# A change to a kernel

A Trainium2 kernel in raw Bass for eight cores. Each change is traced through the code before it is run; then its result is given, and at the end why.

## The inputs

From the reference program:

~~~python
kernel_name = 'mk_seq_preln_d1_jaxref_1024_75665b'
def setup_inputs(seed: int = 0):
    np.random.seed(seed)
    _w = jnp.asarray
    def _L0_attn_setup():
        import jax, jax.numpy as jnp
        import numpy as np
        HEADS = 16
        NUM_CHUNKS = 8
        key = jax.random.key(seed)
        ks = jax.random.split(key, 6)
        B, T, C = (4, 4096, 1024)
        s = 1.0 / np.sqrt(C)
        x = jax.random.normal(ks[0], (B, T, C), jnp.float32)
        Wqkv = jax.random.normal(ks[1], (3 * C, C), jnp.float32) * s
        Wout = jax.random.normal(ks[2], (C, C), jnp.float32) * s
        bout = jnp.zeros((C,), jnp.float32)
        Wl1 = jax.random.normal(ks[3], (64, 1), jnp.float32)
        bl1 = jnp.zeros((64,), jnp.float32)
        Wl2 = jax.random.normal(ks[4], (HEADS, 64), jnp.float32) * 0.125
        bl2 = jnp.zeros((HEADS,), jnp.float32)
        return dict(x=x, Wqkv=Wqkv, Wout=Wout, bout=bout, Wl1=Wl1, bl1=bl1, Wl2=Wl2, bl2=bl2)
    _L0_attn_in = _L0_attn_setup()
    def _L0_ffn_setup():
        import jax, jax.numpy as jnp
        import numpy as np
        HIDDEN_SIZE = 1024
        NUM_EXPERTS = 8
        MOE_INTERMEDIATE_SIZE = 1408
        NUM_EXPERTS_PER_TOK = 2
        SHARED_EXPERT_INTERMEDIATE_SIZE = 2816
        B, T = (2, 1024)
        W_SCALE = 0.02
        key = jax.random.key(seed)
        ks = jax.random.split(key, 8)
        H, E, I, SI = (HIDDEN_SIZE, NUM_EXPERTS, MOE_INTERMEDIATE_SIZE, SHARED_EXPERT_INTERMEDIATE_SIZE)
        return {'x': jax.random.normal(ks[0], (B, T, H), jnp.float32), 'gate_w': jax.random.normal(ks[1], (E, H), jnp.float32) * W_SCALE, 'experts_gate_up': jax.random.normal(ks[2], (E, 2 * I, H), jnp.float32) * W_SCALE, 'experts_down': jax.random.normal(ks[3], (E, H, I), jnp.float32) * W_SCALE, 'shared_gate_w': jax.random.normal(ks[4], (SI, H), jnp.float32) * W_SCALE, 'shared_up_w': jax.random.normal(ks[5], (SI, H), jnp.float32) * W_SCALE, 'shared_down_w': jax.random.normal(ks[6], (H, SI), jnp.float32) * W_SCALE, 'shared_expert_gate_w': jax.random.normal(ks[7], (1, H), jnp.float32) * W_SCALE}
    _L0_ffn_in = _L0_ffn_setup()
    _d = {
        "L0_attn_x": _L0_attn_in["x"],
        "L0_attn_Wqkv": _L0_attn_in["Wqkv"],
        "L0_attn_Wout": _L0_attn_in["Wout"],
        "L0_attn_bout": _L0_attn_in["bout"],
        "L0_attn_Wl1": _L0_attn_in["Wl1"],
        "L0_attn_bl1": _L0_attn_in["bl1"],
        "L0_attn_Wl2": _L0_attn_in["Wl2"],
        "L0_attn_bl2": _L0_attn_in["bl2"],
        "L0_ffn_gate_w": _L0_ffn_in["gate_w"],
        "L0_ffn_experts_gate_up": _L0_ffn_in["experts_gate_up"],
        "L0_ffn_experts_down": _L0_ffn_in["experts_down"],
        "L0_ffn_shared_gate_w": _L0_ffn_in["shared_gate_w"],
        "L0_ffn_shared_up_w": _L0_ffn_in["shared_up_w"],
        "L0_ffn_shared_down_w": _L0_ffn_in["shared_down_w"],
        "L0_ffn_shared_expert_gate_w": _L0_ffn_in["shared_expert_gate_w"],
    }
    _x0 = _d["L0_attn_x"]
    _d["L0_attn_x"] = jax.random.normal(jax.random.fold_in(jax.random.key(seed), 1), (8, 2048, 1024), dtype=_x0.dtype)
    del _x0
    return _d
~~~

## The kernel

This version passes the check below. Parts that the changes do not touch are left out, as marked.

~~~python
import contextlib
import numpy as np
import concourse.bass as bass
import concourse.mybir as mybir
from concourse.bass_utils import run_bass_kernel_spmd
F32 = mybir.dt.float32
BF16 = mybir.dt.bfloat16
I32 = mybir.dt.int32
U32 = mybir.dt.uint32
AF = mybir.ActivationFunctionType
ALU = mybir.AluOpType
AX = mybir.AxisListType
T = 2048
C = 1024
KC = 8
NT = 16
NP = 8
NG = 32
E = 8
I_MOE = 1408
NE = 9
NCORE = 8
NBLK = 39
SPL = 21
NPIECE = (8192, 14336, 11264)
P1 = NPIECE[0]
P2 = NPIECE[0] + NPIECE[1]
ROW = sum(NPIECE)
NW = 768
OOB = 4095
CORDER = (1, 6, 2, 5, 3, 4)
B_HI = 0
B_XL = 0
B_XN = 6144
B_WQK = 8192
B_V = 24576
B_LO = 33792
B_WOUT = B_LO
B_BOUT = B_LO + P1
B_XR = B_BOUT + 2048
B_EX = B_XR + 8192
B_XN2 = B_LO + P2
B_XT32 = B_XN2 + 4096
B_ATN = B_XT32 + 4096
B_ATT2 = B_ATN + 1024
B_XNT2 = 67584
B_WV = B_XNT2 + 8192
B_SCR = 83968
S_ATT = 0
S_XNT = 6144
S_QK = 14336
S_SQ = 17408
B_END = B_SCR + 19968
K_DE = 0
K_K128 = 8
K_BI = 23
K_LE = 62
K_ROWM = 126
K_GE = 127
K_G39 = 135
K_NT = 143
K_PT = 144
N_CST = 146
def build_nc():
    nc = bass.Bass("TRN2", target_bir_lowering=False)
    d_x = nc.dram_tensor("x", [T, C], F32, kind="ExternalInput")
    d_wqk = nc.dram_tensor("wqk", [128, 16384], F32, kind="ExternalInput")
    d_wv = nc.dram_tensor("wv", [128, 8192], F32, kind="ExternalInput")
    d_wout = nc.dram_tensor("wout", [128, 8192], F32, kind="ExternalInput")
    d_ffnw = [nc.dram_tensor(f"ffnw{q}", [NW, NPIECE[q]], F32, kind="ExternalInput")
              for q in range(3)]
    d_edw = nc.dram_tensor("edw", [256, ROW], F32, kind="ExternalInput")
    d_shw = nc.dram_tensor("shw", [256, ROW], F32, kind="ExternalInput")
    d_gw = nc.dram_tensor("gw", [128, KC * NE], F32, kind="ExternalInput")
    d_bout = nc.dram_tensor("boutp", [128, C], F32, kind="ExternalInput")
    d_idn = nc.dram_tensor("idn", [128, 128], F32, kind="ExternalInput")
    d_onesf = nc.dram_tensor("onesf", [128, 128], F32, kind="ExternalInput")
    d_ups = nc.dram_tensor("ups", [128, 128], F32, kind="ExternalInput")
    d_wl1t = nc.dram_tensor("wl1t", [1, 64], F32, kind="ExternalInput")
    d_bl1 = nc.dram_tensor("bl1c", [64, 1], F32, kind="ExternalInput")
    d_wl2t = nc.dram_tensor("wl2t", [65, 16], F32, kind="ExternalInput")
    d_cst = nc.dram_tensor("cst", [128, N_CST], F32, kind="ExternalInput")
    d_rows = nc.dram_tensor("rows0", [128, 16], I32, kind="ExternalInput")
    d_iota = nc.dram_tensor("iota0", [128, 128], F32, kind="ExternalInput")
    d_val = nc.dram_tensor("val0", [128, 192], F32, kind="ExternalInput")
    d_zero = nc.dram_tensor("zrows", [128, C], F32, kind="ExternalInput")
    d_out = nc.dram_tensor("out", [T + 128, C], F32, kind="ExternalOutput")
    d_wb = [nc.dram_tensor(f"wb{q}", [NW, NPIECE[q]], BF16) for q in range(2)] + [d_ffnw[2]]
    d_xn = nc.dram_tensor("xnd", [T + 128, C], BF16)
    BIG = nc.alloc_sbuf_tensor("big", [128, B_END], BF16)
    IDN32 = nc.alloc_sbuf_tensor("idn32", [128, 128], F32)
    ONESF = nc.alloc_sbuf_tensor("onesf_sb", [128, 128], BF16)
    IDB = nc.alloc_sbuf_tensor("idb", [128, 128], BF16)
    UPS = nc.alloc_sbuf_tensor("upss", [128, 128], BF16)
    GW = nc.alloc_sbuf_tensor("gwsb", [128, KC * NE], F32)
    LGA = nc.alloc_sbuf_tensor("lga", [128, NT * NE], F32)
    LCOL = nc.alloc_sbuf_tensor("lcols", [128, 256], F32)
    WL1T = nc.alloc_sbuf_tensor("wl1ts", [1, 64], F32)
    BL1 = nc.alloc_sbuf_tensor("bl1s", [64, 1], F32)
    WL2T = nc.alloc_sbuf_tensor("wl2ts", [65, 16], F32)
    ST1 = [nc.alloc_sbuf_tensor(f"sta{i}", [128, 18], F32) for i in range(2)]
    ST2 = [nc.alloc_sbuf_tensor(f"stb{i}", [128, 18], F32) for i in range(2)]
    MXB = [nc.alloc_sbuf_tensor(f"mxb{i}", [128, 4], F32) for i in range(2)]
    PRD = [nc.alloc_sbuf_tensor(f"prd{i}", [128, 2], F32) for i in range(2)]
    NEGB = [nc.alloc_sbuf_tensor(f"negb{i}", [128, 2], F32) for i in range(3)]
    RC = nc.alloc_sbuf_tensor("rcs", [128, 4], F32)
    PB = [nc.alloc_psum_tensor(f"pb{i}", [128, 512], F32) for i in range(8)]
    def bfv(off, n, p=128):
        return BIG[0:p, off:off + n]
    def f32v(off, nf, p=128):
        return BIG[0:p, off:off + 2 * nf].bitcast(F32)
    WQK = bfv(B_WQK, 16384)
    WV = bfv(B_WV, 8192)
    WOUT = bfv(B_WOUT, 8192)
    VB = [bfv(B_V + i * 4160, 4160) for i in range(2)]
    EXB = [bfv(B_EX + i * 1024, 1024) for i in range(4)]
    XL = [f32v(B_XL + i * 2048, 1024) for i in range(3)]
    XR = [f32v(B_XR + i * 2048, 1024) for i in range(4)]
    BOUT = f32v(B_BOUT, 1024)
    XN2 = [f32v(B_XN2 + i * 2048, 1024) for i in range(2)]
    XT32 = [f32v(B_XT32 + i * 2048, 1024) for i in range(2)]
    XN = [bfv(B_XN + i * 1024, 1024) for i in range(2)]
    ATN = [bfv(B_ATN + i * 512, 512) for i in range(2)]
    ATT = [bfv(B_SCR + S_ATT + i * 512, 512) for i in range(12)] + [
        bfv(B_ATT2 + i * 512, 512) for i in range(4)]
    XNT = [bfv(B_SCR + S_XNT + i * 4096, 4096) for i in range(2)]
    QR = [bfv(B_SCR + S_QK + i * 1024, 512) for i in range(3)]
    KR = [bfv(B_SCR + S_QK + i * 1024 + 512, 512) for i in range(3)]
    SQ = [bfv(B_SCR + S_SQ + i * 512, 512) for i in range(4)]
    XNT2 = [bfv(B_XNT2 + i * 4096, 4096) for i in range(4)]
    WS = bfv(0, B_XNT2)
    HI = B_HI
    LO = B_LO
    LOGP = f32v(B_XN2, 2048, 1)
    H1 = f32v(B_XN2 + 4096, 2048, 65)
    def sc(off, n, p=128):
        return BIG[0:p, B_SCR + off:B_SCR + off + n]
    def scf(off, nf, p=128):
        return BIG[0:p, B_SCR + off:B_SCR + off + 2 * nf].bitcast(F32)
    HR = [sc(i * 512, 512) for i in range(24)]
    SGB = [sc(12288, 512), sc(12800, 512)]
    XA = [f32v(B_XNT2 + i * 2048, 1024) for i in range(2)]
    f0 = 13312
    CST = scf(f0, N_CST)
    f0 += 2 * N_CST
    RT = []
# ... lines 147 to 150 left out
    TE = scf(f0, NBLK * 8)
# ... lines 152 to 162 left out
    EB = scf(f0, NBLK + 1)
    f0 += 80
    DE = scf(f0, NBLK + 1)
    f0 += 80
    WUP = sc(f0, 80).bitcast(U32)
    f0 += 80
    WDN = sc(f0, 80).bitcast(U32)
# ... lines 170 to 172 left out
    ROWSU = sc(f0, 32).bitcast(U32)
    ROWSI = sc(f0, 32).bitcast(I32)
    f0 += 32
    BLS = scf(f0, 32)
    f0 += 64
    SLS = scf(f0, 32)
# ... lines 179 to 181 left out
    VAL = sc(f0, 192)
    f0 += 192
    IOB = sc(f0, 128)
    f0 += 128
    IXU = sc(f0, 80).bitcast(U32)
    f0 += 80
    IXW = scf(f0, NBLK + 1)
    f0 += 80
    SELT = sc(f0, 128)
# ... lines 191 to 193 left out
    XG = [bfv(b1, 1024), bfv(b1 + 1024, 1024)] + [sc(i * 1024, 1024) for i in range(4)]
    XTB = [bfv(b1 + 2048, 1024), bfv(b1 + 3072, 1024)]
    HB = bfv(b2, I_MOE)
    HTB = bfv(b2 + 2048, I_MOE)
    YB = [f32v(b3, 1024), f32v(b3 + 2048, 1024), scf(4096, 1024), scf(6144, 1024)]
    OHS = [bfv(b1 + i * 1664, 512) for i in (0, 1)]
    OHB = [bfv(b1 + i * 1664 + 512, 4 * NBLK) for i in (0, 1)]
    TBR = [bfv(b1 + i * 1664 + 704, 24 * NBLK) for i in (0, 1)]
    def xa_of(t):
        return XA[t % 2] if t < 14 else YB[t - 14]
    def v3(ap, e=8):
        return ap.rearrange("p (t e) -> p t e", e=e)
    LG3 = v3(LGA[:], NE)
    KDE = CST[:, K_DE:K_DE + 8]
    K128 = CST[:, K_K128:K_K128 + 15]
    KBI = CST[:, K_BI:K_BI + NBLK]
    KLE = v3(CST[:, K_LE:K_LE + 64])
    KROWM = CST[:, K_ROWM:K_ROWM + 1]
    KGE = CST[:, K_GE:K_GE + 8]
    KG39 = CST[:, K_G39:K_G39 + 8]
    KNT = CST[:, K_NT:K_NT + 1]
    KPT = CST[:, K_PT:K_PT + 1]
    ORDER = [(0, 0), (0, 1), (0, 2)]
# ... lines 217 to 221 left out
    def slot(b):
        return ORDER[b][0]
    def nth(b):
        return ORDER[b][1]
    def blk(b):
        return nth(b) if slot(b) == 0 else NBLK - 1 - nth(b)
    def after(b):
        rest = [j for j in range(b + 1, NBLK) if slot(j) == slot(b)]
        return rest[0] if rest else None
    def may_need(b):
        j = blk(b)
        return range(1, min(j, 6) + 1) if slot(b) == 0 else range(max(1, j - 31), 7)
    def cols(c0, c1):
        n = -(-(c1 - c0) // 4096)
        w = (c1 - c0) // n
        return [(c0 + i * w, c0 + (i + 1) * w if i < n - 1 else c1) for i in range(n)]
    NPC = [len(cols(0, n)) for n in NPIECE]
    def xl_of(t):
        return XR[t] if t < 4 else XL[(t - 4) % 3]
    def i_c(tg, i):
        return tg * 22 + i
    def sh_base(i):
        return (HI, i) if i < 11 else (LO, i - 11)
    SLICES = [(k, q, c0, c1) for k in range(6) for q, c0, c1 in (
        (0, 0, 4096), (0, 4096, 8192), (1, 0, 3584), (1, 3584, 7168), (1, 7168, 10752),
        (1, 10752, 14336))]
    def gu_off(i, kc, up):
        q, r = i // 4, i % 4
        w = 512 if q < 2 else 384
        return q * 8192 + kc * 2 * w + up * w + r * 128
    def d_off(i):
        return NPIECE[0] + NPIECE[1] + i * 1024
# ... lines 254 to 263 left out
    def t_done(use):
        return ("xte", use[1] + 1) if use[0] == "x" else ("hte", use[1] * 3 + use[2] + 1)
    QC = ((0, 4), (4, 4), (8, 3))
    NSTEP = 36
    def at_step(t_):
        return 8 * (t_ // 4) - 8 + 2 * (t_ % 4) + (t_ < 8)
    SCHED = [("ls", 0), ("ls", 1), ("ln", 0), ("lx", 0), ("ls", 2), ("ln", 1), ("lx", 1),
# ... lines 271 to 321 left out
        SCHED.append(("step", g))
    for kind, lo, hi in (("lx", 0, NT), ("ln", 0, NT), ("ls", 0, NT)):
        assert [it[1] for it in SCHED if it[0] == kind] == list(range(lo, hi)), kind
    late = {}
    for i in range(8):
        late[i] = [("l2n", 11 + i), ("fx", 10 + i, 0), ("fx", 10 + i, 1), ("g", 9 + i)]
        late[i] = [it for it in late[i] if 0 <= it[1] < NT and it not in SCHED]
    for tg in range(4):
        for i in range(22):
            if tg == 0 and i < 4:
                SCHED += [("o", 12 + i, 0), ("o", 12 + i, 1), ("l2", 12 + i)]
            SCHED.append(("sc", tg, i))
            if i == 1 and tg:
                SCHED.append(("sd", tg - 1))
            if tg == 0:
                SCHED += late.get(i, [])
            for at, item in (((0, 8), "soft"), ((0, 12), "top2"), ((1, 4), "ranks"),
                             ((1, 6), "places"), ((1, 10), "steps")):
                if (tg, i) == at:
                    SCHED.append((item,))
# ... lines 342 to 351 left out
        (t_, hf) for t_ in range(NT) for hf in (0, 1)]
    a_uses, t7_uses = [], []
    for it in SCHED:
        k_ = it[0]
# ... lines 356 to 373 left out
    def o_bank(it):
        return PB[a_of[it] % 2] if it[1] < 12 else PB[4 + it[2]]
    def s_bank(u, hp):
        return PB[3 + (2 * u + hp) % 3]
    names = ("sIN", "sQK0", "sQK1", "sQK2", "sQK3", "sWV", "sWO", "sW", "sPA",
             "sPB", "sPC", "sLA", "sLB", "sLC", "sXL0", "sXL1", "sXL2", "sX0", "sX1", "sX2", "sX3",
             "sXR0", "sXR1", "sXR2", "sXR3", "sS20", "sS21", "sS22", "sS23", "sBO", "sXN0", "sXN1", "sZ", "sZP",
             "sCN", "sCB", "sG0", "sG1", "sG2", "sG3", "sG4", "sG5", "sID", "sUP", "sLM", "sWa0", "sWa1", "sWb0", "sWb1",
             "sWc0", "sWc1", "sSA", "sSH0", "sSH1",
             "sCV0", "sCV1", "sCV2", "sCV3", "sCV4", "sCV5",
# ... lines 384 to 390 left out
    with contextlib.ExitStack() as stack:
        S = {nm: stack.enter_context(nc.semaphore(nm)) for nm in names}
        block = stack.enter_context(nc.Block())
        @block.sync
        def _(eng):
            def load_xl(t):
                if t >= 7:
                    eng.wait_ge(S["ln1"], t - 2)
                eng.dma_start(XL[(t - 4) % 3], d_x[t * 128:(t + 1) * 128, :]
                              ).then_inc(S["sXL%d" % ((t - 4) % 3)], 16)
            def load_xr(t):
                if t >= 4:
                    eng.wait_ge(S["sS2%d" % (t % 4)], 16 * (t // 4))
                    eng.wait_ge(S["ln2"], t - 3)
                else:
                    eng.wait_ge(S["ln1"], 4)
                eng.dma_start(XR[t % 4], d_x[t * 128:(t + 1) * 128, :]
                              ).then_inc(S["sXR%d" % (t % 4)], 16)
            for t in range(4):
                eng.dma_start(XR[t], d_x[t * 128:(t + 1) * 128, :]
# ... lines 411 to 418 left out
            for it in SCHED:
                if it[0] == "ln" and 4 <= it[1] < NT - 3:
                    load_xl(it[1] + 3)
                elif it[0] == "step" and it[1] == 5:
                    eng.dma_start(BOUT, d_bout[:]).then_inc(S["sBO"], 16)
                    for t in range(4):
                        load_xr(t)
                    eng.dma_start(d_out[T:T + 128, :], d_zero[:]).then_inc(S["sZ"], 16)
                elif it[0] == "l2n" and it[1] + 4 < NT:
                    load_xr(it[1] + 4)
            eng.wait_ge(S["sg"], 1)
            eng.wait_ge(S["att"], NG)
            eng.wait_ge(S["lxe"], NT)
            eng.dma_start(CST, d_cst[:]).then_inc(S["sCN"], 16)
            eng.dma_start(ROWSI, d_rows[:]).then_inc(S["sCN"], 16)
        @block.gpsimd
        def _(eng):
# ... lines 436 to 448 left out
            eng.dma_start(UPS[:], d_ups[:]).then_inc(S["sUP"], 16)
            eng.dma_start(d_xn[T:T + 128, :], d_zero[:]).then_inc(S["sZP"], 16)
            def convert(i):
                k, q, c0, c1 = SLICES[i]
                rows = slice((CORDER[k] - 1) * 128, CORDER[k] * 128)
                eng.dma_start(d_wb[q][rows, c0:c1], d_ffnw[q][rows, c0:c1]
                              ).then_inc(S["sCV%d" % k], 16)
            def load_w(o, src, c0, c1, sem):
                for a, b in cols(c0, c1):
                    eng.dma_start(bfv(o + a, b - a), src[:, a:b]).then_inc(S[sem], 16)
            def add_shared(t):
                eng.wait_ge(S["sde"], 2 * t + 2)
                eng.indirect_dma_start(
                    d_out[:], bass.IndirectOffsetOnAxis(ap=ROWSU[:, t:t + 1], axis=0),
                    xa_of(t), None, compute_op=ALU.add).then_inc(S["sSH%d" % (t % 2)], 16)
            def square(which, g):
                i = 2 * g + which
                eng.wait_ge(S["ke" if which else "qe"], g + 1)
                if i >= 4:
                    eng.wait_ge(S["bmm"], i - 3)
                x = KR[g % 3] if which else QR[g % 3]
                eng.tensor_tensor(SQ[i % 4], x, x, ALU.mult).then_inc(S["sq"], 1)
            def bound(g):
                eng.wait_ge(S["bm"], 2 * g + 2)
                if g >= 2:
                    eng.wait_ge(S["negb"], g - 1)
                eng.tensor_tensor(PRD[g % 2][:], MXB[g % 2][:, 0:2], MXB[g % 2][:, 2:4],
                                  ALU.mult).then_inc(S["prd"], 1)
            def gather(b):
                k = blk(b)
                eng.indirect_dma_start(
                    XG[b % 6], None, d_xn[:],
                    bass.IndirectOffsetOnAxis(ap=IXU[:, k:k + 1], axis=0)
                ).then_inc(S["sG%d" % (b % 6)], 16)
            def add_bout(t):
                eng.wait_ge(S["sXR%d" % (t % 4)], 16 * (t // 4 + 1))
                eng.tensor_tensor(XR[t % 4], XR[t % 4], BOUT, ALU.add
                                  ).then_inc(S["xrb"], 1)
            conv = 0
            for it in SCHED:
# ... lines 489 to 494 left out
                elif it[0] == "step":
                    g = it[1]
                    if 7 <= g < 11:
                        if g == 7:
                            eng.wait_ge(S["sBO"], 16)
                        add_bout(g - 7)
                    if 8 <= g < 32 and g % 2 == 0:
                        eng.wait_ge(S["st"], 2 * (g - 1))
                        convert(conv)
                        conv += 1
                    if g == 24:
                        eng.wait_ge(S["ln1"], NT)
                        eng.wait_ge(S["lx"], NT)
                        load_w(HI, d_shw[0:128, :], 0, P1, "sPA")
                    if g == 32:
                        eng.wait_ge(S["kmm"], NG)
                        load_w(HI, d_shw[0:128, :], P1, P2, "sPB")
                    if g == 34:
                        eng.wait_ge(S["av"], 64)
                        load_w(HI, d_shw[0:128, :], P2, ROW, "sPC")
                elif it[0] == "o" and it[2] == 1 and 4 <= it[1] + 2 < NT:
                    add_bout(it[1] + 2)
                elif it[0] == "l2n":
                    t = it[1]
                    eng.wait_ge(S["ln2"], t + 1)
                    eng.dma_start(d_xn[t * 128:(t + 1) * 128, :], XN2[t % 2]
                                  ).then_inc(S["sXN%d" % (t % 2)], 16)
                elif it[0] == "fx" and it[2] == 1:
                    t = it[1]
                    eng.wait_ge(S["fxe"], 2 * t + 2)
                    if t >= 8:
                        eng.wait_ge(S["vmm"], 32)
                    eng.tensor_copy(
                        XNT2[t // 4].rearrange("p (c t) -> p c t", c=KC)[
# ... lines 529 to 531 left out
                elif it[0] == "sc":
                    tg, i = it[1:]
                    c = i_c(tg, i)
                    if c == 3:
                        eng.wait_ge(S["omm"], 32)
                        load_w(LO, d_shw[128:256, :], 0, P1, "sLA")
                    if c == 5:
                        eng.wait_ge(S["ln2"], NT)
                        for k in range(4):
                            eng.wait_ge(S["sS2%d" % k], 64)
                        load_w(LO, d_shw[128:256, :], P1, P2, "sLB")
                    if c == 7:
                        eng.wait_ge(S["ge"], NT)
                        eng.wait_ge(S["xc"], NT)
                        eng.wait_ge(S["sXN0"], 128)
                        eng.wait_ge(S["sXN1"], 128)
                        load_w(LO, d_shw[128:256, :], P2, ROW, "sLC")
                    if i in ((12, 14, 16, 18, 20), tuple(range(2, 20, 2)), tuple(range(2, 20, 2)), (2,))[tg]:
                        eng.wait_ge(S["sg"], c - 1)
                        convert(conv)
                        conv += 1
                    if c == 10:
                        eng.wait_ge(S["sg"], 8)
                        eng.dma_start(IOB, d_iota[:]).then_inc(S["sCB"], 16)
                        eng.dma_start(VAL, d_val[:]).then_inc(S["sCB"], 16)
                    if c == 77:
                        eng.wait_ge(S["su"], 77)
                        load_w(HI, d_edw[0:128, :], 0, P1, "sWa0")
                        load_w(HI, d_edw[0:128, :], P1, P2, "sWb0")
                        eng.wait_ge(S["tf"], 1)
                        eng.wait_ge(S["sZP"], 16)
                        gather(0)
                        gather(1)
                elif it[0] == "sd" and it[1] < 3:
                    if it[1] == 0:
                        eng.wait_ge(S["sCN"], 32)
                        eng.wait_ge(S["sZ"], 16)
                    for t in range(4):
                        add_shared(4 * it[1] + t)
            last_row = eng.to_reg(NW - 1)
            def weights(b, q):
                col = WDN[:, blk(b):blk(b) + 1] if slot(b) else WUP[:, blk(b) - 1:blk(b)]
                o = (LO if slot(b) else HI) + (0, P1, P2)[q]
                eng.indirect_dma_start(
                    WS[:, o:o + NPIECE[q]], None, d_wb[q][:],
                    bass.IndirectOffsetOnAxis(ap=col, axis=0),
                    bounds_check=last_row, oob_is_err=False
                ).then_inc(S["sW%s%d" % ("abc"[q], slot(b))], 16)
            def scatter(b):
                eng.wait_ge(S["rye"], 2 * b + 2)
                if b:
                    eng.wait_ge(S["sSA"], 16 * b)
                else:
                    eng.wait_ge(S["sSH0"], 128)
                    eng.wait_ge(S["sSH1"], 128)
                k = blk(b)
                eng.indirect_dma_start(
                    d_out[:], bass.IndirectOffsetOnAxis(ap=IXU[:, k:k + 1], axis=0),
                    YB[b % 4], None, compute_op=ALU.add).then_inc(S["sSA"], 16)
            eng.wait_ge(S["su"], 88)
            load_w(LO, d_edw[128:256, :], 0, P1, "sWa1")
# ... lines 593 to 624 left out
            def mm(out, lhsT, rhs, start, stop):
                return eng.matmul(out, lhsT, rhs, start=start, stop=stop,
                                  skip_group_check=True)
            def bank_a(use):
                i = a_of[use]
                if i >= 2:
                    eng.wait_ge(S[a_uses[i - 2][1]], a_uses[i - 2][2])
                return PB[i % 2]
            def bank_7(use):
                i = t7_of[use]
                if i:
                    eng.wait_ge(S[t7_uses[i - 1][1]], t7_uses[i - 1][2])
                return PB[7]
# ... lines 638 to 664 left out
            def bound(which, g):
                i = 2 * g + which
                if i:
                    eng.wait_ge(S["bm"], i)
                eng.wait_ge(S["sq"], i + 1)
                if i == 0:
                    eng.wait_ge(S["sW"], 16)
                mm(PB[2][:], ONESF[:], SQ[i % 4], True, True).then_inc(S["bmm"], 1)
# ... lines 673 to 708 left out
            def turn(g):
                o = bank_7(("at", g))[:].bitcast(BF16)
                eng.wait_ge(S["atn"], 2 * g + 2)
                for t in range(4):
                    m = eng.transpose(o[:, t * 128:(t + 1) * 128],
                                      ATN[g % 2][:, t * 128:(t + 1) * 128], IDB[:])
                m.then_inc(S["atm"], 1)
            def v_unit(s_, j):
                t, hf = j // 2, j % 2
                b = bank_a(("v", s_, j))
                eng.wait_ge(S["lxe"], 4 * s_ + t + 1)
                eng.wait_ge(S["sWV"], 32)
                for kc in range(KC):
                    o = kc * 1024 + hf * 512
                    x0 = kc * 512 + t * 128
                    m = mm(b[:], XNT[s_ % 2][:, x0:x0 + 128], WV[:, o:o + 512],
                           kc == 0, kc == KC - 1)
                m.then_inc(S["vmm"], 1)
# ... lines 727 to 796 left out
            def ranks():
                eng.wait_ge(S["rsel"], 1)
                eng.wait_ge(S["sde"], 8)
                eng.wait_ge(S["sUP"], 16)
                mm(PB[4][:, 0:128], UPS[:], SELT, True, False)
                for s_ in range(1, 16):
                    n = (16 - s_) * 8
                    mm(PB[4][:, s_ * 8:128], ONESF[:], SELT[:, 0:n], False, s_ == 15)
                for t in range(16):
                    m = mm(PB[4][:, 128:136], ONESF[:], SELT[:, t * 8:(t + 1) * 8],
                           t == 0, t == 15)
                m.then_inc(S["rrk"], 1)
            def table(n):
                eng.wait_ge(S["tbd"], n + 1)
                if n == 0:
                    eng.wait_ge(S["sde"], 16)
                for i in range(4):
                    m = mm(PB[4][:, 0:6 * NBLK], OHS[n % 2][:, i * 128:(i + 1) * 128],
                           TBR[n % 2][:, i * 6 * NBLK:(i + 1) * 6 * NBLK],
                           n + i == 0, n == 7 and i == 3)
                m.then_inc(S["tm"], 1)
# ... lines 818 to 876 left out
            def t_bank(use):
                i = t_of[use]
                if i >= 2:
                    nm, val = t_done(t_uses[i - 2])
                    eng.wait_ge(S[nm], val)
                else:
                    eng.wait_ge(S["sde"], 32)
                return PB[4 + i % 2][:].bitcast(BF16)
            def x_t(b):
                o = t_bank(("x", b))
                eng.wait_ge(S["sG%d" % (b % 6)], 16 * (b // 6 + 1))
                for kc in range(KC):
                    m = eng.transpose(o[:, kc * 128:(kc + 1) * 128],
                                      XG[b % 6][:, kc * 128:(kc + 1) * 128], IDB[:])
                m.then_inc(S["xt"], 1)
            def h_t(b, q):
                o = t_bank(("h", b, q))
                eng.wait_ge(S["rh"], 3 * b + q + 1)
                c0, nq = QC[q]
                for i in range(nq):
                    m = eng.transpose(o[:, i * 128:(i + 1) * 128],
                                      HB[:, (c0 + i) * 128:(c0 + i + 1) * 128], IDB[:])
                m.then_inc(S["ht"], 1)
# ... lines 900 to 951 left out
        def _(eng):
            def act(out, in_, func, bias=0.0, scale=1.0):
                return eng.activation(out, in_, func, bias=bias, scale=scale)
            def norm(out, x, st):
                act(st[:, 16:17], st[:, 15:16], AF.Ln)
                eng.drain()
                act(st[:, 16:17], st[:, 16:17], AF.Exp, scale=-0.5)
                eng.drain()
                act(st[:, 17:18], st[:, 14:15], AF.Identity, scale=st[:, 16:17])
                eng.drain()
                return act(out, x, AF.Identity, bias=st[:, 17:18], scale=st[:, 16:17])
            def lam_a(part):
                if part == 0:
                    eng.wait_ge(S["ip1"], 1)
                    act(LOGP, LOGP, AF.Ln).then_inc(S["logp"], 1)
                elif part == 1:
                    eng.wait_ge(S["sLM"], 48)
                    for i in range(4):
                        eng.wait_ge(S["l1"], i + 1)
                        act(H1[0:64, i * 512:(i + 1) * 512], PB[3 + i][0:64, :], AF.Relu,
                            bias=BL1[:]).then_inc(S["rel"], 1)
                else:
                    eng.wait_ge(S["l2"], 1)
                    act(LCOL[:], PB[3][:, 0:256], AF.Exp, scale=-1.0).then_inc(S["lexp"], 1)
            for it in SCHED:
                k_ = it[0]
                if k_ == "lam":
                    lam_a(it[1])
                elif k_ == "ln":
                    t_ = it[1]
                    eng.wait_ge(S["ls"], t_ + 1)
                    if t_ >= 2:
                        eng.wait_ge(S["lx"], t_ - 1)
                    norm(XN[t_ % 2], xl_of(t_), ST1[t_ % 2]).then_inc(S["ln1"], 1)
                elif k_ == "q":
                    g = it[1]
                    eng.wait_ge(S["qmm"], g + 1)
                    if g >= 3:
                        eng.wait_ge(S["st"], 2 * (g - 3) + 2)
                        eng.wait_ge(S["sq"], 2 * (g - 3) + 1)
                    act(QR[g % 3], PB[a_of[it] % 2][:], AF.Copy, scale=0.125
                        ).then_inc(S["qe"], 1)
                elif k_ == "st":
                    g, c = it[1], it[2]
                    s_, p, u = g // 8, g % 8, 2 * g + c
                    if u == 0:
                        eng.wait_ge(S["lcol"], 1)
                    eng.wait_ge(S["st"], u + 1)
                    eng.wait_ge(S["negb"], g + 1)
                    if u >= 4:
                        eng.wait_ge(S["av"], u - 3)
                    for hp in (0, 1):
                        for kt in (0, 1):
# ... lines 1005 to 1020 left out
                elif k_ == "l2n":
                    t_ = it[1]
                    eng.wait_ge(S["l2s"], t_ + 1)
                    if t_ >= 2:
                        eng.wait_ge(S["fx"], 2 * (t_ - 1))
                        eng.wait_ge(S["sXN%d" % (t_ % 2)], 16 * (t_ // 2))
                    else:
                        eng.wait_ge(S["l2"], 1)
                    eng.dma_start(d_out[t_ * 128:(t_ + 1) * 128, :], XR[t_ % 4]
                                  ).then_inc(S["sS2%d" % (t_ % 4)], 16)
                    norm(XN2[t_ % 2], XR[t_ % 4], ST2[t_ % 2]).then_inc(S["ln2"], 1)
                elif k_ == "fx":
                    t_, hf = it[1], it[2]
                    eng.wait_ge(S["fx"], 2 * t_ + hf + 1)
                    if t_ >= 2:
                        eng.wait_ge(S["gmm"], t_ - 1)
# ... lines 1037 to 1044 left out
                elif k_ == "soft":
                    eng.wait_ge(S["ge"], NT)
                    eng.wait_ge(S["rd1"], 1)
                    act(SGT, LG3[:, :, 8], AF.Exp, scale=-1.0).then_inc(S["rsg"], 1)
                    act(EX, T1, AF.Exp).then_inc(S["rex"], 1)
                elif k_ == "sc":
                    c = i_c(*it[1:])
                    eng.wait_ge(S["sg"], c + 1)
                    if c >= 2:
                        eng.wait_ge(S["sh"], c - 1)
                    act(SGB[c % 2], PB[c % 2][:], AF.Silu).then_inc(S["ssil"], 1)
            def x_evict(b):
                eng.wait_ge(S["xt"], b + 1)
                if b >= 2:
                    eng.wait_ge(S["ru"], 3 * (b - 1))
                elif b == 1:
                    eng.wait_ge(S["su"], 88)
                eng.copy(XTB[b % 2], PB[4 + t_of[("x", b)] % 2][:].bitcast(BF16)
                         ).then_inc(S["xte"], 1)
# ... lines 1064 to 1078 left out
        def _(eng):
            def tt_(out, a, b, op):
                return eng.tensor_tensor(out, a, b, op)
            def ts1(out, a, s, op):
                return eng.tensor_single_scalar(out, a, s, op)
            def red(out, a, op):
                return eng.tensor_reduce(out, a, AX.X, op)
            def over_t(a):
                return a.unsqueeze(1).broadcast_to((128, 16, 8))
            def over_e(a):
                return a.unsqueeze(2).broadcast_to((128, 16, 8))
            def over_b(a):
                return a.unsqueeze(1).broadcast_to((128, NBLK, 8))
            def over_be(a):
                return a[:, 0:NBLK].unsqueeze(2).broadcast_to((128, NBLK, 8))
            def norm_stats(x, st):
                eng.bn_stats(st[:, 0:6], x[:, 0:512])
                eng.bn_stats(st[:, 6:12], x[:, 512:1024])
                eng.drain()
                eng.bn_aggr(st[:, 12:14], st[:, 0:12])
                eng.drain()
                ts1(st[:, 14:15], st[:, 12:13], -1.0, ALU.mult)
                return ts1(st[:, 15:16], st[:, 13:14], 1e-5, ALU.add)
            SC3, T13, OH13, OH23, POS3, EX3 = [
                v3(a) for a in (SC, T1, OH1, OH2, POS, EX)]
            def top2():
                eng.wait_ge(S["rsg"], 1)
                ts1(SM16, SGT, 1.0, ALU.add)
# ... lines 1107 to 1246 left out
            def s_sum(i):
                t, hf = i // 2, i % 2
                eng.wait_ge(S["sd"], i + 1)
                if 2 <= t < 14:
                    eng.wait_ge(S["sSH%d" % (t % 2)], 16 * (t // 2))
                ts1(xa_of(t)[:, hf * 512:(hf + 1) * 512], PB[4 + i % 4][:],
                    SGT[:, t:t + 1], ALU.mult).then_inc(S["sde"], 1)
            for it in SCHED:
                k_ = it[0]
                if k_ == "lam":
                    if it[1] == 0:
                        eng.wait_ge(S["iota"], 1)
                        ts1(LOGP, LOGP, 1.0, ALU.add).then_inc(S["ip1"], 1)
                        eng.memset(H1[64:65, :], 1.0).then_inc(S["hone"], 1)
                        for i in (0, 1):
# ... lines 1262 to 1268 left out
                elif k_ == "ls":
# ... lines 1270 to 1274 left out
                    if t_ >= 2:
                        eng.wait_ge(S["ln1"], t_ - 1)
                    norm_stats(xl_of(t_), ST1[t_ % 2]).then_inc(S["ls"], 1)
                elif k_ == "lx":
                    t_ = it[1]
                    s_, t = t_ // 4, t_ % 4
                    eng.wait_ge(S["lx"], t_ + 1)
                    if s_ >= 2:
                        eng.wait_ge(S["kmm"], 8 * (s_ - 1))
                        eng.wait_ge(S["vmm"], 8 * (s_ - 1))
                    eng.tensor_copy(
                        XNT[s_ % 2].rearrange("p (c t) -> p c t", c=KC)[
# ... lines 1287 to 1289 left out
                elif k_ == "k":
                    g = it[1]
                    eng.wait_ge(S["kmm"], g + 1)
                    if g >= 3:
                        eng.wait_ge(S["st"], 2 * (g - 3) + 2)
                        eng.wait_ge(S["sq"], 2 * (g - 3) + 2)
                    eng.tensor_copy(KR[g % 3], PB[a_of[it] % 2][:]).then_inc(S["ke"], 1)
                elif k_ in ("bq", "bk"):
                    g = it[1]
                    i = 2 * g + (k_ == "bk")
                    o = 2 * (k_ == "bk")
                    eng.wait_ge(S["bmm"], i + 1)
                    if g >= 2:
                        eng.wait_ge(S["prd"], g - 1)
# ... lines 1304 to 1306 left out
                elif k_ == "av":
                    g, c = it[1], it[2]
                    eng.wait_ge(S["av"], 2 * g + c + 1)
                    if g >= 2:
                        eng.wait_ge(S["atm"], g - 1)
# ... lines 1312 to 1327 left out
                elif k_ == "v":
                    s_, j = it[1], it[2]
                    t, hf = j // 2, j % 2
                    eng.wait_ge(S["vmm"], 8 * s_ + j + 1)
                    if s_ >= 2:
                        eng.wait_ge(S["av"], 16 * (s_ - 1))
                    o = t * 1040 + hf * 520
                    eng.tensor_copy(
# ... lines 1336 to 1338 left out
                elif k_ == "o":
                    t_, hf = it[1], it[2]
                    eng.wait_ge(S["omm"], 2 * t_ + hf + 1)
                    eng.wait_ge(S["xrb"], t_ + 1)
                    x = XR[t_ % 4][:, hf * 512:(hf + 1) * 512]
                    tt_(x, o_bank(it)[:], x, ALU.add).then_inc(S["x2"], 1)
                elif k_ == "l2":
                    t_ = it[1]
                    if t_ >= 2:
                        eng.wait_ge(S["ln2"], t_ - 1)
                    eng.drain()
                    norm_stats(XR[t_ % 4], ST2[t_ % 2]).then_inc(S["l2s"], 1)
                elif k_ == "soft":
                    eng.wait_ge(S["ge"], NT)
                    eng.wait_ge(S["sCN"], 32)
                    red(MX1, LG3[:, :, 0:8], ALU.max)
# ... lines 1355 to 1366 left out
                elif k_ == "sc":
                    c = i_c(*it[1:])
                    eng.wait_ge(S["su"], c + 1)
                    eng.wait_ge(S["ssil"], c + 1)
                    if c >= 24:
                        eng.wait_ge(S["sd"], 8 * ((c - 24) // 22 + 1))
                    tt_(HR[c % 24], SGB[c % 2], PB[2 + c % 2][:], ALU.mult
                        ).then_inc(S["sh"], 1)
                elif k_ == "sd":
                    for j in range(8):
                        s_sum(it[1] * 8 + j)
            def h_evict(b, q):
                c0, nq = QC[q]
                eng.wait_ge(S["ht"], 3 * b + q + 1)
                if b:
                    eng.wait_ge(S["rd"], 2 * b)
                eng.tensor_copy(HTB[:, c0 * 128:(c0 + nq) * 128],
                                PB[4 + t_of[("h", b, q)] % 2][:].bitcast(BF16)[:, 0:nq * 128]
                                ).then_inc(S["hte"], 1)
            def h_mul(b, q):
                k = 3 * b + q
                c0, nq = QC[q]
                eng.wait_ge(S["ru"], k + 1)
                eng.wait_ge(S["rsil"], k + 1)
                if k >= 3:
                    eng.wait_ge(S["ht"], k - 2)
                tt_(HB[:, c0 * 128:(c0 + nq) * 128], SGB[k % 2][:, 0:nq * 128],
                    PB[1 + 2 * (k % 2)][:, 0:nq * 128], ALU.mult).then_inc(S["rh"], 1)
            def y_evict(b):
                k = blk(b)
                for hf in (0, 1):
                    eng.wait_ge(S["rd"], 2 * b + hf + 1)
                    if b >= 4:
                        eng.wait_ge(S["sSA"], 16 * (b - 3))
                    elif b < 2:
                        eng.wait_ge(S["sSH%d" % b], 128)
                    ts1(YB[b % 4][:, hf * 512:(hf + 1) * 512], PB[6 + hf][:],
                        IXW[:, k:k + 1], ALU.mult).then_inc(S["rye"], 1)
# ... lines 1405 to 1417 left out
_NC_CACHE = {}
def _get_nc():
    if "nc" not in _NC_CACHE:
        _NC_CACHE["nc"] = build_nc()
    return _NC_CACHE["nc"]
def _chunked_fm(a):
    k, o = a.shape
    return np.ascontiguousarray(
        a.reshape(k // 128, 128, o).transpose(1, 0, 2).reshape(128, -1))
# ... lines 1427 to 1441 left out
    for hf in (0, 1):
        cols = slice(hf * I_MOE, (hf + 1) * I_MOE)
# ... lines 1444 to 1487 left out
def unpack_out(o):
    return o[0:T]
def kernel(**inputs):
    in_maps = prep_in_maps(inputs)
    nc = _get_nc()
    res = run_bass_kernel_spmd(nc, in_maps, core_ids=list(range(NCORE)))
    outs = [np.ascontiguousarray(unpack_out(np.asarray(res.results[b]["out"])))
            for b in range(NCORE)]
    return np.stack(outs, axis=0).astype(np.float32)
~~~

## The check

Each version is built for the chip and then run in the instruction-level simulator with its race detector on. The run must end, and the outputs must be finite and agree with the reference within bounds. A version can fail by a data race, a semaphore race, a deadlock, NaN or inf, wrong values, a read of memory that it has not written, or a refusal by the build. The simulator fills memory that was never written with NaN and refuses most reads of bytes that still belong to an earlier tile.

## Change 1, to the kernel above

~~~diff
--- before.py
+++ after.py
@@ -128,6 +128,14 @@
     KR = [bfv(B_SCR + S_QK + i * 1024 + 512, 512) for i in range(3)]
     SQ = [bfv(B_SCR + S_SQ + i * 512, 512) for i in range(4)]
     XNT2 = [bfv(B_XNT2 + i * 4096, 4096) for i in range(4)]
+    XD = [f32v(B_SCR + S_XNT + i * 2048, 1024) for i in range(4)]
+    ST3 = nc.alloc_sbuf_tensor("stc", [128, 72], F32)
+    def xr_of(t):
+        return XR[t % 4] if t < 12 else XD[t - 12]
+    def st2_of(t):
+        return ST2[t % 2] if t < 12 else ST3[:, (t - 12) * 18:(t - 11) * 18]
+    def sem_xr(t):
+        return ("sXR%d" % (t % 4), 16 * (t // 4 + 1)) if t < 12 else ("sXD%d" % (t - 12), 16)
     WS = bfv(0, B_XNT2)
     HI = B_HI
     LO = B_LO
@@ -322,20 +330,21 @@
         SCHED.append(("step", g))
     for kind, lo, hi in (("lx", 0, NT), ("ln", 0, NT), ("ls", 0, NT)):
         assert [it[1] for it in SCHED if it[0] == kind] == list(range(lo, hi)), kind
-    late = {}
-    for i in range(8):
-        late[i] = [("l2n", 11 + i), ("fx", 10 + i, 0), ("fx", 10 + i, 1), ("g", 9 + i)]
-        late[i] = [it for it in late[i] if 0 <= it[1] < NT and it not in SCHED]
+    SCHED += [("o", 12, 0), ("o", 12, 1), ("l2", 12), ("l2n", 11), ("g", 10),
+              ("o", 13, 0), ("o", 13, 1), ("l2", 13), ("o", 14, 0), ("o", 14, 1), ("l2", 14),
+              ("fx", 11, 0), ("fx", 11, 1), ("o", 15, 0), ("o", 15, 1), ("l2", 15), ("lr",)]
+    late = {0: [("l2n", 12), ("g", 11)], 1: [("l2n", 13), ("fx", 12, 0)], 2: [("fx", 12, 1)],
+            3: [("l2n", 14), ("fx", 13, 0), ("g", 12)], 4: [("fx", 13, 1)],
+            5: [("l2n", 15), ("fx", 14, 0), ("g", 13)], 6: [("fx", 14, 1)],
+            7: [("fx", 15, 0), ("g", 14)], 8: [("fx", 15, 1)], 9: [("g", 15)]}
     for tg in range(4):
         for i in range(22):
-            if tg == 0 and i < 4:
-                SCHED += [("o", 12 + i, 0), ("o", 12 + i, 1), ("l2", 12 + i)]
             SCHED.append(("sc", tg, i))
             if i == 1 and tg:
                 SCHED.append(("sd", tg - 1))
             if tg == 0:
                 SCHED += late.get(i, [])
-            for at, item in (((0, 8), "soft"), ((0, 12), "top2"), ((1, 4), "ranks"),
+            for at, item in (((0, 12), "soft"), ((0, 16), "top2"), ((1, 4), "ranks"),
                              ((1, 6), "places"), ((1, 10), "steps")):
                 if (tg, i) == at:
                     SCHED.append((item,))
@@ -377,7 +386,7 @@
         return PB[3 + (2 * u + hp) % 3]
     names = ("sIN", "sQK0", "sQK1", "sQK2", "sQK3", "sWV", "sWO", "sW", "sPA",
              "sPB", "sPC", "sLA", "sLB", "sLC", "sXL0", "sXL1", "sXL2", "sX0", "sX1", "sX2", "sX3",
-             "sXR0", "sXR1", "sXR2", "sXR3", "sS20", "sS21", "sS22", "sS23", "sBO", "sXN0", "sXN1", "sZ", "sZP",
+             "sXD0", "sXD1", "sXD2", "sXD3", "sXR0", "sXR1", "sXR2", "sXR3", "sS20", "sS21", "sS22", "sS23", "sBO", "sXN0", "sXN1", "sZ", "sZP",
              "sCN", "sCB", "sG0", "sG1", "sG2", "sG3", "sG4", "sG5", "sID", "sUP", "sLM", "sWa0", "sWa1", "sWb0", "sWb1",
              "sWc0", "sWc1", "sSA", "sSH0", "sSH1",
              "sCV0", "sCV1", "sCV2", "sCV3", "sCV4", "sCV5",
@@ -398,6 +407,11 @@
                     eng.wait_ge(S["ln1"], t - 2)
                 eng.dma_start(XL[(t - 4) % 3], d_x[t * 128:(t + 1) * 128, :]
                               ).then_inc(S["sXL%d" % ((t - 4) % 3)], 16)
+            def load_xd(t):
+                eng.wait_ge(S["kmm"], 24 if t < 14 else 32)
+                eng.wait_ge(S["vmm"], 24 if t < 14 else 32)
+                eng.dma_start(XD[t - 12], d_x[t * 128:(t + 1) * 128, :]
+                              ).then_inc(S["sXD%d" % (t - 12)], 16)
             def load_xr(t):
                 if t >= 4:
                     eng.wait_ge(S["sS2%d" % (t % 4)], 16 * (t // 4))
@@ -424,8 +438,11 @@
                     for t in range(4):
                         load_xr(t)
                     eng.dma_start(d_out[T:T + 128, :], d_zero[:]).then_inc(S["sZ"], 16)
-                elif it[0] == "l2n" and it[1] + 4 < NT:
+                elif it[0] == "l2n" and it[1] + 4 < 12:
                     load_xr(it[1] + 4)
+                elif it[0] == "step" and it[1] in (27, 33):
+                    for t in (12, 13) if it[1] == 27 else (14, 15):
+                        load_xd(t)
             eng.wait_ge(S["sg"], 1)
             eng.wait_ge(S["att"], NG)
             eng.wait_ge(S["lxe"], NT)
@@ -481,8 +498,9 @@
                     bass.IndirectOffsetOnAxis(ap=IXU[:, k:k + 1], axis=0)
                 ).then_inc(S["sG%d" % (b % 6)], 16)
             def add_bout(t):
-                eng.wait_ge(S["sXR%d" % (t % 4)], 16 * (t // 4 + 1))
-                eng.tensor_tensor(XR[t % 4], XR[t % 4], BOUT, ALU.add
+                nm, val = sem_xr(t)
+                eng.wait_ge(S[nm], val)
+                eng.tensor_tensor(xr_of(t), xr_of(t), BOUT, ALU.add
                                   ).then_inc(S["xrb"], 1)
             conv = 0
             for it in SCHED:
@@ -506,12 +524,9 @@
                         eng.wait_ge(S["ln1"], NT)
                         eng.wait_ge(S["lx"], NT)
                         load_w(HI, d_shw[0:128, :], 0, P1, "sPA")
-                    if g == 32:
+                    if g >= 32:
                         eng.wait_ge(S["kmm"], NG)
-                        load_w(HI, d_shw[0:128, :], P1, P2, "sPB")
-                    if g == 34:
-                        eng.wait_ge(S["av"], 64)
-                        load_w(HI, d_shw[0:128, :], P2, ROW, "sPC")
+                        load_w(HI, d_shw[0:128, :], *cols(P1, P2)[g - 32], "sPB")
                 elif it[0] == "o" and it[2] == 1 and 4 <= it[1] + 2 < NT:
                     add_bout(it[1] + 2)
                 elif it[0] == "l2n":
@@ -532,15 +547,18 @@
                 elif it[0] == "sc":
                     tg, i = it[1:]
                     c = i_c(tg, i)
-                    if c == 3:
+                    if c == 1:
                         eng.wait_ge(S["omm"], 32)
                         load_w(LO, d_shw[128:256, :], 0, P1, "sLA")
-                    if c == 5:
+                    if c == 7:
                         eng.wait_ge(S["ln2"], NT)
                         for k in range(4):
                             eng.wait_ge(S["sS2%d" % k], 64)
                         load_w(LO, d_shw[128:256, :], P1, P2, "sLB")
-                    if c == 7:
+                    if c == 9:
+                        eng.wait_ge(S["av"], 64)
+                        load_w(HI, d_shw[0:128, :], P2, ROW, "sPC")
+                    if c == 11:
                         eng.wait_ge(S["ge"], NT)
                         eng.wait_ge(S["xc"], NT)
                         eng.wait_ge(S["sXN0"], 128)
@@ -1026,9 +1044,25 @@
                         eng.wait_ge(S["sXN%d" % (t_ % 2)], 16 * (t_ // 2))
                     else:
                         eng.wait_ge(S["l2"], 1)
-                    eng.dma_start(d_out[t_ * 128:(t_ + 1) * 128, :], XR[t_ % 4]
+                    eng.dma_start(d_out[t_ * 128:(t_ + 1) * 128, :], xr_of(t_)
                                   ).then_inc(S["sS2%d" % (t_ % 4)], 16)
-                    norm(XN2[t_ % 2], XR[t_ % 4], ST2[t_ % 2]).then_inc(S["ln2"], 1)
+                    if t_ < 12:
+                        norm(XN2[t_ % 2], xr_of(t_), st2_of(t_)).then_inc(S["ln2"], 1)
+                    else:
+                        st = st2_of(t_)
+                        act(XN2[t_ % 2], xr_of(t_), AF.Identity, bias=st[:, 17:18],
+                            scale=st[:, 16:17]).then_inc(S["ln2"], 1)
+                elif k_ == "lr":
+                    eng.wait_ge(S["l2s"], NT)
+                    st = ST3[:].rearrange("p (t c) -> p t c", c=18)
+                    act(st[:, :, 16], st[:, :, 15], AF.Ln)
+                    eng.drain()
+                    act(st[:, :, 16], st[:, :, 16], AF.Exp, scale=-0.5)
+                    eng.drain()
+                    for t in range(4):
+                        act(st[:, t, 17:18], st[:, t, 14:15], AF.Identity,
+                            scale=st[:, t, 16:17])
+                    eng.drain()
                 elif k_ == "fx":
                     t_, hf = it[1], it[2]
                     eng.wait_ge(S["fx"], 2 * t_ + hf + 1)
@@ -1340,14 +1374,14 @@
                     t_, hf = it[1], it[2]
                     eng.wait_ge(S["omm"], 2 * t_ + hf + 1)
                     eng.wait_ge(S["xrb"], t_ + 1)
-                    x = XR[t_ % 4][:, hf * 512:(hf + 1) * 512]
+                    x = xr_of(t_)[:, hf * 512:(hf + 1) * 512]
                     tt_(x, o_bank(it)[:], x, ALU.add).then_inc(S["x2"], 1)
                 elif k_ == "l2":
                     t_ = it[1]
-                    if t_ >= 2:
+                    if 2 <= t_ < 12:
                         eng.wait_ge(S["ln2"], t_ - 1)
                     eng.drain()
-                    norm_stats(XR[t_ % 4], ST2[t_ % 2]).then_inc(S["l2s"], 1)
+                    norm_stats(xr_of(t_), st2_of(t_)).then_inc(S["l2s"], 1)
                 elif k_ == "soft":
                     eng.wait_ge(S["ge"], NT)
                     eng.wait_ge(S["sCN"], 32)
@@ -1370,6 +1404,10 @@
                     eng.wait_ge(S["ssil"], c + 1)
                     if c >= 24:
                         eng.wait_ge(S["sd"], 8 * ((c - 24) // 22 + 1))
+                    elif c == 12:
+                        eng.wait_ge(S["ln2"], NT)
+                        for k in range(4):
+                            eng.wait_ge(S["sS2%d" % k], 64)
                     tt_(HR[c % 24], SGB[c % 2], PB[2 + c % 2][:], ALU.mult
                         ).then_inc(S["sh"], 1)
                 elif k_ == "sd":
~~~

### Trace

1. The diff, in order.
 - New views `XD[0..3]` at `B_SCR + S_XNT + i * 2048`, new tensor `ST3` [128,72], and selectors `xr_of`, `st2_of`, `sem_xr` that move tiles 12 to 15 off `XR`/`ST2`.
 - `SCHED`: output-projection items 12 to 15 go ahead of the shared-expert chunks, followed by `("lr",)`. `late` is rewritten. `soft`/`top2` move to chunks 12 and 16.
 - Names `sXD0..3` are added.
 - Sync: `load_xd`, called at steps 27 and 33; `load_xr` now stops at tile 11.
 - GpSimd: `add_bout` uses the selectors. `sPB` is split over steps 32 to 35. `sLA`, `sLB`, `sPC`, `sLC` are issued at c = 1, 7, 9, 11.
 - ScalarE: `l2n` of tiles 12 to 15 is only the final activation, and `lr` does the batched statistics.
 - VectorE: `o` and `l2` use the selectors, and `sc` at c = 12 waits for `ln2` and the four `sS2` semaphores.

2. Addresses of `XD`, in bf16 columns relative to `B_SCR`. `f32v(off, 1024)` covers `off:off+2048`. So XD[0] = 6144..8192, XD[1] = 8192..10240, XD[2] = 10240..12288, XD[3] = 12288..14336. Earlier owners: XNT[0] = 6144..10240 and XNT[1] = 10240..14336. QR/KR begin at 14336 and ATT[0..11] end at 6144, so neither is touched.
 Later owners: `HR = [sc(i * 512, 512) for i in range(24)]` is 0..12288, so HR[12..23] cover XD[0..2]. `SGB = [sc(12288, 512), sc(12800, 512)]` is 12288..13312. `f0 = 13312` with `CST = scf(f0, N_CST)` is 13312..13604. XD[3] therefore covers both SGB buffers and CST. Each needs an ordering.

3. Earlier owner first: can `load_xd` overwrite XNT still being read? Tiles 12 and 13 wait for `kmm` 24 and `vmm` 24. There are 8 `kmm` and 8 `vmm` per group s_, so these cover s_ = 0..2, the last users of XNT[0]. Tiles 14 and 15 wait for 32 of each, covering s_ = 3 in XNT[1]. The q matmuls read XNT too; `q_or_k` is left out. The Trainium skill's TensorE page says matmuls start and complete in program order, so a q issued before its k is covered. The printed lines do not show that issue order, so only the k and v part closes.

4. The HR overlap: chunk c writes HR[c % 24]. Chunks 0..11 stay in 0..6144. Chunk 12 is the first to reach 6144, and VectorE now holds `elif c == 12: eng.wait_ge(S["ln2"], NT)` plus `sS2k` at 64. Each `sS2k` receives four stores of 16, so 64 means all 16 output stores have read their source. Chunks 13..23 follow on the same engine. XD[0..2] are closed by that wait.

5. Does the same protection cover SGB? ScalarE runs, for every c, `act(SGB[c % 2], PB[c % 2][:], AF.Silu)`, after waiting `sg` c+1 and, for c >= 2, `sh` c-1. Neither refers to `ln2` or `sS23`.
 Order on ScalarE: `lr`, sc 0, l2n 12, sc 1, l2n 13, fx(12,0), sc 2, fx(12,1), sc 3, l2n 14, fx(13,0), sc 4, fx(13,1), sc 5, l2n 15. So SGB[0] is written at c = 0, 2, 4 and SGB[1] at c = 1, 3, 5, all before `l2n` 15 reads XD[3].
 VectorE's use of XD[3] is over by then: `lr` waits `l2s` 16. The first overwrite is thus ordered after the statistics, but before the store and the normalisation of tile 15.

6. At `l2n` 15 the ScalarE queue issues `eng.dma_start(d_out[...], xr_of(t_))` with source XD[3]. Its waits are `l2s` 16, `fx` 28 and `sXN1` 112. Is it ordered against the Silu writes?
 - Chunk 5's Silu into SGB[1] immediately precedes it. Its completion is signalled by `ssil` 6, on which ScalarE does not wait here. Issue on the queue is not completion, so the DMA read of 12800..13312 is unordered with that write.
 - Chunk 6's Silu into SGB[0] follows, waiting for `sg` 7 and `sh` 5. `sh` 5 comes from VectorE chunk 4, before VectorE's wait on `sS2k` at chunk 12. GpSimd's `sS2k` wait at c = 7 is also not among these. So the DMA may still read 12288..12800 while chunk 6 writes it.
 Nothing closes either pair: a data race on XD[3].

7. CST: sync issues `eng.dma_start(CST, d_cst[:])` after `sg` 1, `att` NG and `lxe` NT. `sg` 1 arrives with the first chunk, while `l2n` 15 comes after chunk 5 on ScalarE. CST writes 13312..13604, inside XD[3], unordered with the tile 15 store and activation, neither of which involves `sCN`. No printed line ties `sg` 1 to VectorE's `l2` 15 either; `s_chunk` is left out. That is a second, independent race. It did not exist before the change, when tile 15 lived in XR[3].

8. Values: ordering aside, columns 0..511 of tile 15 (fp32, 12288..13312) would hold Silu outputs viewed as fp32, so the stored residual and XN2 would be wrong. Program order on ScalarE already makes this happen: chunks 0 to 3 are complete by then, since chunk 5's wait for `sh` 4 needs `ssil` 4.

9. Remaining places, the hang question: does any new wait depend on itself? `load_xd` at step 27 waits for group 2 and at step 33 for group 3, neither of which needs tiles 12 to 15. `add_bout(12)` follows o(10), and `add_bout(14)` and `add_bout(15)` follow o(12) and o(13). `xrb` reaches 16. GpSimd c = 7 waits `ln2` 16, after ScalarE's sc 5, and c = 11 waits `ge` 16, where g 15 is in `late[9]`. All precede their waiters in SCHED. No cycle shows in the printed lines; `s_chunk` and `out_proj` remain unseen.

10. `sPB` pieces: `cols(8192, 22528)` gives n = 4, w = 3584, indices g - 32 = 0..3 for steps 32..35. Each inner `cols` gives one piece, so four increments make 64, as the single call gave. This closes by count.

11. `lr`: `st[:, :, 15]` and `[:, :, 14]` are written by `norm_stats` into `ST3` slices at 14 and 15 for each of four tiles, and `l2s` 16 covers them. Columns 16 and 17 are written before being read, with drains between and after. The operands are SBUF fp32 with partitions in dim 0, so they are legal.

12. Forecast. The XD[3] placement over SGB and CST is the deciding fault. The race between the CST load and tile 15's reads, and that between the Silu writes and the tile 15 store, have no ordering wait on any schedule. The wrong residual for tile 15 would follow, but would only be seen at the output comparison, after the race detector has objected.

Verdict before the run: it fails with a data race (chance of passing: 3 in 100).

### Result

The version failed with a data race.

~~~text
RaceCondition: Single-core race (core 0)
WRITE(big) without proper synchronization with prior op READ(big) which is DVE instruction #563, but this WRITE is only synchronized with DVE instructions through #554. The current op is SDMA packets on HWDGE queue of SP (qSPDynamicHW) engines 0,1,2,3,4,5,6,7,8,9,10,11,12,13,14,15 (#39 on engine 0).
Prior Instruction I-14839 : DVE BNStats out=[dt.float32@stc_set+60:[[72, 128], [1, 6]]] in=[dt.float32@big_set+48640:[[51968, 128], [1, 512]]] 
Current Instruction I-125 :  SP DMACopy out=[dt.float32@big_set+48640:[[51968, 128], [1, 146]]] in=[dt.float32@cst_set:[[146, 128], [1, 146]]] queue=qSPDynamicHW mode=Copy oob_is_err=True cce_op=AluOpType.bypass single_packet=False ant_dge_precooked=True  update:S[sCN]+=16
~~~

## Trying a fix

Step 7 found this race: the `CST` load writes fp32 columns 48640 onward, which DVE #563, tile 15's second `BNStats`, reads in `XD[3]`. Step 6's `SGB` race shares that placement. Moving `XD[3]` to `WQK`'s last 2048 columns, idle until `sPC`, mends both.

~~~diff
--- before.py
+++ after.py
@@ -129,5 +129,6 @@
     SQ = [bfv(B_SCR + S_SQ + i * 512, 512) for i in range(4)]
     XNT2 = [bfv(B_XNT2 + i * 4096, 4096) for i in range(4)]
-    XD = [f32v(B_SCR + S_XNT + i * 2048, 1024) for i in range(4)]
+    XD = [f32v(B_SCR + S_XNT + i * 2048, 1024) for i in range(3)] + [
+        f32v(B_WQK + 14336, 1024)]
     ST3 = nc.alloc_sbuf_tensor("stc", [128, 72], F32)
     def xr_of(t):
~~~

`XD[3]` becomes columns 22528 to 24576. `sPB` ends at 22528 and `VB` begins at 24576. `load_xd(15)` already waits for `kmm` 32, the guard `sPB` uses for `WQK`. `sPC` at c = 9 follows GpSimd's c = 7 waits for `ln2` 16 and every `sS2` at 64, so all uses have ended. No count or space total changes. The main risk is a second fault in left-out bank or chunk waits under the new order. Chance of passing: 85 in 100.

The patched version passed the check.

The run confirms that the check passes with only `XD[3]` moved; the patched version was not run on a chip. The patch cures the fault: `CST` and `SGB` no longer share bytes with tile 15, and no wait is added. It gives up no part of the change, since tile 15 is still loaded at step 33. No run separates the `CST` overlap from the `SGB` overlap. Whether `kmm` 32 also covers the last q reads of `WQK` rests on the left-out `q_or_k`; in the run that passed the detector reported nothing there.

## Why change 1 failed

The rule comes from the code and the message: a load into reused bytes must be ordered after every earlier read of them. `sg` 1, `att` NG and `lxe` NT, the waits before the `CST` load, do not cover VectorE's statistics of tile 15. Before the change tile 15 lived in `XR[3]`, away from the scratch, so those waits were enough.

A chip would be harmed: the Trainium skill's overview calls unsynced access to the same memory a real hazard, and the `SGB` overlap overwrites tile 15 in ScalarE's own order (not run).

The trace in hindsight. The forecast was right. Step 2 decided it by the addresses, and step 7 named the `CST` load, including that nothing printed ties `sg` 1 to tile 15's statistics, which is the pair reported.

The result settles step 7's open doubt, resting on the left-out `s_chunk`: nothing there orders the read. Steps 6 and 8 named a second fault, Silu writes into `SGB` before tile 15's store; no run shows it separately, and the patched version lacks it, since 22528..24576 of `BIG` lies below the scratch. Step 3 left the q reads of `XNT` open because `q_or_k` is left out; the pass shows the detector raised nothing there for `XD[0..2]`, which stay in those bytes. Step 9's search for a hang is borne out too: the patched version ran to its end, the unseen code included. Its remark that group 3 does not need tiles 12 to 15 holds only for the output-projection items and `XD`: `v_unit` waits for `lxe` up to 16, which is the first norm of those tiles. Step 2's list of later owners is incomplete: the buffers placed from `f0` = 13604 on, partly left out, also fall in the old `XD[3]` as far as 14336. The patch clears that overlap as well.

To carry over. When a tile moves into reused scratch, compute its full range and list every later owner of those bytes, loads of constants included; for each one, find an ordering, by a wait, a chain of waits or an order that the engine keeps, that covers all of the tile's reads, statistics and stores alike.
